# A change to a kernel

A Trainium2 kernel in raw Bass. Each change is traced through the code before it is run; then its result is given, and at the end why.

## The inputs

From the reference program:

~~~python
kernel_name = 'mk_sandwich_d1_jaxref_r8_cb19c7'
~~~

The reference program's inputs, by name, type and shape:

~~~text
L0_attn_x: float32 [4, 1024, 256]
L0_attn_W_DQ: float32 [256, 256]
L0_attn_W_UQ: float32 [256, 256]
L0_attn_W_DKV: float32 [64, 256]
L0_attn_W_UK: float32 [256, 64]
L0_attn_W_UV: float32 [256, 64]
L0_attn_W_O: float32 [256, 256]
L0_attn_b_O: float32 [256]
L0_ffn_SU_ug: float32 [256]
L0_ffn_SU_dp: float32 [1024]
L0_ffn_Wscale_ug: float32 [2048]
L0_ffn_Wscale_dp: float32 [256]
L0_ffn_W_up: float32 [1024, 256]
L0_ffn_W_gate: float32 [1024, 256]
L0_ffn_W_down: float32 [256, 1024]
~~~

## The kernel

This version passes the check below. Parts that the changes do not touch are left out, as marked.

~~~python
from contextlib import ExitStack
import concourse.bass as bass
from concourse import mybir
P = 128
B, N, D = 4, 1024, 256
H, DH = 16, 16
CKV = 64
J = 1024
TT = N // P
CH = 512
NCH = N // CH
TC = CH // P
DT = D // P
JT = J // P
QUAD = 4
QUADS = H // QUAD
VW = DH + 1
FOLDS = (DT * 2 * J // CH, JT // 2)
STRIPS = [(0, 0), (0, 1), (0, 2), (1, 0), (1, 1), (2, 0)]
KS = len(STRIPS) * DH
KM = KS + 3
SA_END, PROJECT_START = 0.70, 0.72
ROOT_STEPS = {"ln1": 2, "lna": 4, "lnx": 4, "lnf": 4}
AHEAD = 98
PARTS = 4
LAST_KEYS = (3, 4)
GATE_PART = DT - 1
KEY_TILES = [0, 1, 2, 3, 7, 6, 5, 4]
EPS = 1e-5
MASKED = -3.0e38
F32 = mybir.dt.float32
BF16 = mybir.dt.bfloat16
ALU = mybir.AluOpType
ACT = mybir.ActivationFunctionType
AX_X = mybir.AxisListType.X
def score_pieces():
    return [(h, qt, k0, min((qt + 1) * P - k0, CH))
            for h in range(QUAD) for qt in range(TT) for k0 in range(0, (qt + 1) * P, CH)]
def maxima(ahead, quad, rings="X"):
    return [("sa", ahead, quad) + piece + (rings[n % len(rings)],)
            for n, piece in enumerate(score_pieces())] + [("mt", ahead, quad)]
def all_maxima(ahead, rings="X"):
    return [step for quad in range(QUADS) for step in maxima(ahead, quad, rings)]
def ring_of(step):
    return step[7] if step[0] == "sa" else RING[step[0]]
def work(step):
    kind = step[0]
    if kind == "sa":
        return 0.42 * step[6], [("DVE", 70 + 1.04 * step[6])]
    if kind == "st":
        keys = (TT - step[2]) * P
        mask = [("Pool", 600)] if step[3] == QUAD - 1 else []
        return 0.42 * keys, [("ACT", 60 + 0.84 * keys)] + mask
    if kind == "pv":
        copy = [("ACT", 480)] if step[2] == LAST_KEYS[step[3]] else []
        return 1.83 * (CH * (step[3] + 1) - max(CH * step[3], step[2] * P)), copy
    if kind in ("gu", "dn") and not ends(step):
        return 860, [("ACT", 480)] if kind == "gu" and step[3] == GATE_PART else []
    if kind == "ln2":
        return 0, ([("DVE", 400), ("Pool", 1900)], [("DVE", 3200), ("Pool", 1900)], [("ACT", 1800)])[step[2]]
    return {
        "gu": (860, [("DVE", 1300)]), "dn": (860, [("ACT", 270), ("DVE", 550), ("Pool", 1500)]),
        "fin": (0, [("ACT", 450), ("Pool", 650)]), "q": (1720, [("ACT", 480), ("DVE", 1050)]),
        "k": (860, [("ACT", 480), ("DVE", 1050)]), "ckv": (1720, [("ACT", 480)]), "v": (860, [("ACT", 480)]),
        "xt": (860, [("ACT", 480)]), "x2t": (860, [("ACT", 480)]), "ln1": (0, [("DVE", 7000)]),
        "ct": (430, [("DVE", 650)]), "cn": (215, [("ACT", 270)]), "wo": (860, [("DVE", 700)]),
        "wq": (3400, [("ACT", 480)]), "wug": (860, [("ACT", 520), ("Pool", 1150)]),
        "wd": (860, [("ACT", 640), ("Pool", 1250)]), "mix": (0, [("DVE", 5500)]), "mt": (200, [("DVE", 1500)]), "stack": (0, []),
    }[kind]
def needs(step):
    kind = step[0]
    if kind == "st" and step[2:] == (KEY_TILES[0], 0) and ("mt", 0, step[1]) in all_maxima(0)[AHEAD:]:
        return [("mt", 0, step[1])]
    if kind == "pv":
        return [("st", step[1], step[2], QUAD - 1)]
    if kind == "sa" and step[1]:
        return [("stack",)]
    if kind in ("q", "ckv"):
        return [("xt", step[-1], c) for c in range(DT)]
    if kind in ("k", "v"):
        return [("ckv", step[-1] if kind == "k" else 2 * step[1] // TC)]
    if kind == "stack":
        return [("k", DT - 1, NCH - 1), ("st", QUADS - 1, KEY_TILES[-1], QUAD - 1)]
    if kind == "ln2":
        return [("wo", TC * step[1] + TC - 1) if step[2] == 0 else ("ln2", step[1], step[2] - 1)]
    if kind == "ct":
        half = step[1] // TC
        return [("pv", QUADS - 1, LAST_KEYS[half], half)]
    if kind == "gu":
        return [("x2t", step[1], c) for c in range(DT)]
    return {
        "xt": [("ln1",)], "wug": [("mix", 0)], "wd": [("mix", 1)],         "cn": [("ct", step[-1])], "wo": [("cn", step[-1])], "x2t": [("ln2", step[1], 2)] if len(step) > 2 else [],
        "dn": [("gu", step[1], JT - 1)] if len(step) > 2 else [], "fin": [("dn",) + step[1:]],
    }.get(kind, [])
LATENCY = 140
DMA_TIME = {"mt": 4000, "stack": 14000}
class Merge:
    def __init__(self):
        self.free = {"PE": 0, "ACT": 0, "DVE": 0, "Pool": 0}
        self.slots = {ring: [0, 0] for ring in "SVX"}
        self.ready, self.more_needs = {}, {}
    def starts(self, step):
        kind, start = step[0], self.free["PE"]
        if kind == "v" and ("pv", QUADS - 1, KEY_TILES[-1], 1) not in self.ready:
            return None
        if kind == "st":
            before = read_before(step[1], step[2])
            if before and ("pv",) + before + (1,) not in self.ready:
                return None
        for other in needs(step) + self.more_needs.get(kind, []):
            if other not in self.ready:
                return None
            start = max(start, self.ready[other] + LATENCY)
        if kind in RING and kind != "pv" and (kind not in ("gu", "dn") or step[3] == 0):
            start = max(start, self.slots[ring_of(step)][0] + LATENCY)
        if kind in ("mt", "xt"):
            start = max(start, self.free["DVE"] + LATENCY)
        return start
    def emit(self, step):
        kind, now = step[0], self.starts(step)
        pe, others = work(step)
        if kind in RING:
            self.free["PE"] = now = now + pe
        for engine, time in others:
            self.free[engine] = now = max(self.free[engine], now + LATENCY) + time
            if kind == "dn" and engine == "ACT":
                free = now
        if kind in RING and kind != "pv" and ends(step):
            slots = self.slots[ring_of(step)]
            slots.pop(0)
            slots.append(free if kind == "dn" else now)
        self.ready[step[:3] if kind in ("gu", "dn") else step] = now + DMA_TIME.get(kind, 0)
    def run(self, main, *sides, carry=None):
        streams = [list(main)] + [list(side[0]) for side in sides] + [carry or []]
        ranks = [0.0] + [side[1] for side in sides] + [0.2]
        spans = [None] + [side[1:] if len(side) == 3 else None for side in sides] + [None]
        total = [sum(map(weight, stream)) for stream in streams]
        done, result = [0.0] * len(streams), []
        while any(streams[:-1]):
            best = None
            for i, stream in enumerate(streams):
                if not stream:
                    continue
                start = self.starts(stream[0])
                if start is None:
                    continue
                ahead = ranks[i]
                if spans[i]:
                    pace = (done[0] / total[0] - spans[i][0]) / (spans[i][1] - spans[i][0])
                    ahead = done[i] / total[i] - pace
                    if streams[0] and ahead > 0:
                        continue
                key = round(max(start - self.free["PE"], 0) / 50), ahead - (stream[0][0] == "st")
                if best is None or key < best[0]:
                    best = key, i
            i = best[1] if best else next(i for i, stream in enumerate(streams) if stream)
            step = streams[i].pop(0)
            done[i] += weight(step)
            self.emit(step)
            result.append(step)
        return result
def weight(step):
    pe, others = work(step)
    return pe + sum(time for _, time in others)
def place_of(kt):
    return KEY_TILES.index(kt)
def probs_half(kt):
    return place_of(kt) % 2
def probs_column(kt, query):
    return query if kt <= TC else query - kt * P
def read_before(quad, kt):
    def columns(k):
        return set(range(probs_column(k, k * P), probs_column(k, N - 1) + 1, P))
    for n in range(TT * quad + place_of(kt) - 1, -1, -1):
        other = n // TT, KEY_TILES[n % TT]
        if probs_half(other[1]) == probs_half(kt) and columns(other[1]) & columns(kt):
            return other
    return None
def attention(quads):
    return ([("st", quad, kt, h) for quad in quads for kt in KEY_TILES for h in range(QUAD)],
            [("pv", quad, kt, half) for quad in quads for kt in KEY_TILES for half in range(kt // TC, 2)])
def project():
    return ([("xt", ch, c) for ch in range(NCH) for c in range(DT)]
            + [("q", dt, ch) for dt in range(DT) for ch in range(NCH)]
            + [("ckv", ch) for ch in range(NCH)]
            + [("k", dt, ch) for dt in range(DT) for ch in range(NCH)])
def values():
    return [("v", n) for n in range(TT // 2)]
def gates(ch):
    return [("gu", ch, jt, part) for jt in range(JT) for part in range(PARTS)]
def down(ch):
    steps = []
    for t in range(TC + 1):
        steps += [("dn", ch, t, part) for part in range(PARTS)] if t < TC else []
        steps += [("fin", ch, t - 1)] if t else []
    return steps
def after_attention():
    steps = []
    for t in range(TT + 2):
        for tag, tile in (("ct", t), ("cn", t - 1), ("wo", t - 2)):
            if 0 <= tile < TT:
                steps.append((tag, tile))
        if t - 2 in (TC - 1, TT - 1):
            steps += [("ln2", (t - 2) // TC, phase) for phase in range(3)]
    return steps
def schedule(segment):
    if segment not in schedules:
        schedules[segment] = make_schedule(segment)
    return schedules[segment]
# ... lines 210 to 217 left out
        for step in steps:
# ... lines 219 to 227 left out
    after = after_attention()
# ... lines 229 to 238 left out
RING = {"st": "S", "sa": "X", "mt": "X", "xt": "X", "q": "X", "ckv": "X", "v": "X", "k": "X",
        "ct": "S", "cn": "X", "wo": "X", "x2t": "X", "gu": "S", "dn": "V", "wq": "X", "wug": "S",
        "wd": "V"}
def ends(step):
    return step[0] not in ("gu", "dn") or step[3] == PARTS - 1
def results(segment):
    gate = [("gate",) + step[1:3] if step[0] == "gu" and step[3] == GATE_PART else step
            for step in schedule(segment)]
    return [step[:3] if step[0] in ("gu", "dn") else step for step in gate if ends(step)]
class PsumTurns:
    def __init__(self):
        self.place, self.count = {}, {}
        for segment in ("first", "body", "last"):
            turn, count = {"S": 0, "V": 0, "X": 0}, {}
            for step in schedule(segment):
                if step[0] == "pv":
                    slot, step = f"V{step[3]}", ("pv", step[1], step[3])
                    if (segment, step) in self.place:
                        continue
                elif step[0] in ("gu", "dn") and step[3]:
                    continue
                elif step[0] in RING:
                    ring = ring_of(step)
                    slot = f"{ring}{turn[ring] % 2}"
                    turn[ring] += 1
                else:
                    continue
                if step[0] in ("gu", "dn"):
                    step = step[:3]
                self.place[segment, step] = slot, count.get(slot, 0)
                count[slot] = count.get(slot, 0) + 1
            self.count[segment] = count
    def of(self, segment, b, *step):
        slot, before = self.place[segment, step]
        if segment != "first":
            before = self.count["first"].get(slot, 0) + before + b * self.count["body"].get(slot, 0)
        return slot, before
LINKS = {"ln1": 1, "mt": 2, "ct": 1, "wo": 1, "gu": 1, "dn": 1}
def links_of(step):
    return (0, 2, 0)[step[2]] if step[0] == "ln2" else LINKS.get(step[0], 0)
class Links:
    def __init__(self):
        self.total = {s: sum(links_of(step) for step in schedule(s) if ends(step))
                      for s in ("first", "body", "last")}
        self.now = 0
    def start(self, segment, b):
        assert segment == "first" or self.now == self.total[self.segment]
        self.segment, self.now = segment, 0
        self.base = 0 if segment == "first" else self.total["first"] + b * self.total["body"]
    def count(self):
        self.now += 1
        return self.base + self.now
def wait_past(engine, semaphore, count):
    if not (isinstance(count, int) and count == 0):
        engine.wait_ge(semaphore, count)
def layer(nc, x, w_dq, w_uq_t, w_dkv_t, w_uk_t, w_uv_t, w_o_t, b_o, su_ug, su_dp, wscale_ug,
          wscale_dp, w_up_t, w_gate_t, w_down_t, hadamard, identity, causal, ones, out):
    turns = PsumTurns()
# ... lines 297 to 299 left out
    q_scratch = nc.dram_tensor("q_scratch", [3, H, DH, N], BF16, kind="Internal")
    k_scratch = nc.dram_tensor("k_scratch", [3, H, DH, N], BF16, kind="Internal")
    with ExitStack() as ctx:
        def sb(name, shape, dt=F32):
            return ctx.enter_context(nc.sbuf_tensor(name, shape, dt))
        def sem(name):
            return ctx.enter_context(nc.semaphore(name))
        psum = {}
        for ring, width in (("S", 2 * CH), ("V", CH), ("X", CH)):
            for i in range(2):
                psum[f"{ring}{i}"] = ctx.enter_context(nc.psum_tensor(f"psum_{ring}{i}", [P, width], F32))
# ... lines 311 to 331 left out
        v_ones = sb("v_ones", [P, TT, H * VW + 16])
        probs = sb("probs", [P, 2, QUAD, N])
        ctx_raw = sb("ctx_raw", [P, QUADS, N])
        ctx_n = sb("ctx_n", [P, 2, D])
        ctx_nT = sb("ctx_nT", [P, 2, D])
        row_max = sb("row_max", [P, QUAD, TT])
        row_max0 = sb("row_max0", [P, QUAD, TT - TC])
        max_rest = sb("max_rest", [QUAD * TT, P])
        max_parts = sb("max_parts", [QUAD * TT, 3, P], BF16)
        rden = sb("rden", [P, 2, H])
        norms = ("ln1", "lna", "lnx", "lnf")
# ... lines 343 to 355 left out
        ffn_raw = spare[:, 4 * CH:5 * CH].rearrange("p (i n) -> p i n", i=2)
        ffn_n = spare[:, 5 * CH:6 * CH].rearrange("p (i n) -> p i n", i=2)
        w_raw = probs[:, 0].rearrange("p h n -> p (h n)").rearrange("p (c j) -> p c j", c=DT)
        w_mix = probs[:, 1].rearrange("p h n -> p (h n)").rearrange("p (c j) -> p c j", c=DT)
        d_mix = [ctx_raw[:, 2 * i:2 * i + 2, :].rearrange("p a n -> p (a n)") for i in range(2)]
        scale_ug = xr[:].rearrange("p t d -> p (t d)")
        scale_dp = ctx_nT[:, 0]
        w_dq_sb = q_stack[:, 0, :].bitcast(F32).rearrange("p (t c) -> p t c", t=DT)
        w_uq_sb = q_stack[:, 1, :].bitcast(F32).rearrange("p (t c) -> p t c", t=DT)
        psum_filled = {s: sem(f"psum_filled_{s}") for s in psum}
        psum_taken = {s: sem(f"psum_taken_{s}") for s in psum}
        proj_loaded = sem("proj_loaded")
        ffn_loaded = sem("ffn_loaded")
        xa_loaded = sem("xa_loaded")
        xr_loaded = sem("xr_loaded")
        out_stored = sem("out_stored")
        pads_ready = sem("pads_ready")
        ones_loaded = sem("ones_loaded")
        w_mixed = sem("w_mixed")
        folded = sem("folded")
        ln1_stats = sem("ln1_stats")
        root_steps = {k: sem(f"root_steps_{k}") for k in norms}
        xn_ready = sem("xn_ready")
        part0_ready = sem("part0_ready")
        part1_ready = sem("part1_ready")
        part2_ready = sem("part2_ready")
        parts_stored = sem("parts_stored")
        stacks_loaded = sem("stacks_loaded")
        row_max_ready = sem("row_max_ready")
        max_parts_ready = sem("max_parts_ready")
        max_loaded = sem("max_loaded")
        masked = sem("masked")
        ln2_stats = sem("ln2_stats")
        x2n_ready = sem("x2n_ready")
        gate_filled = sem("gate_filled")
        tanh_ready = sem("tanh_ready")
        ln3_stats = sem("ln3_stats")
        ffn_ready = sem("ffn_ready")
        out_ready = sem("out_ready")
        dve_done = sem("dve_done")
        started = sem("started")
        block = ctx.enter_context(nc.Block())
        def segments(engine, emit):
            emit("first", -1)
            with engine.Fori(0, B - 1) as b:
                emit("body", b)
            emit("last", B - 1)
        def wait_apart(engine, semaphore, count):
            if not isinstance(count, int):
                engine.compute_val(count)
            engine.wait_ge(started, 1)
            engine.wait_ge(semaphore, count)
        def chunk(ch):
            return slice(CH * ch, CH * (ch + 1))
        @block.sync
        def _(sp):
            sp.dma_start(xa[:], x_tiles[0]).then_inc(xa_loaded, 16)
            sp.dma_start(w_dq_sb, w_dq.rearrange("(t p) c -> p t c", p=P)).then_inc(proj_loaded, 16)
            sp.dma_start(w_uq_sb, w_uq_t.rearrange("(t p) c -> p t c", p=P)).then_inc(proj_loaded, 16)
            sp.dma_start(ident[:], identity).then_inc(proj_loaded, 16)
            sp.wait_ge(pads_ready, 1)
            sp.dma_start(wdkv[:, :, 0:CKV], w_dkv_t.rearrange("(t p) c -> p t c", p=P)).then_inc(proj_loaded, 16)
            sp.dma_start(wuk[0:CKV, :], w_uk_t).then_inc(proj_loaded, 16)
            sp.dma_start(wuv[0:CKV, :], w_uv_t).then_inc(proj_loaded, 16)
            for dst, src in (
                (w_raw[:, :, 0:J], w_up_t.rearrange("(t p) j -> p t j", p=P)),
                (w_raw[:, :, J:2 * J], w_gate_t.rearrange("(t p) j -> p t j", p=P)),
                (d_mix[0].rearrange("p (t c) -> p t c", c=D), w_down_t.rearrange("(t p) c -> p t c", p=P)),
                (hada[:], hadamard), (mask[:], causal),
                (signs_ug[:], su_ug),
                (signs_dp[:], su_dp),
                (scale_ug, wscale_ug.partition_broadcast(P)), (scale_dp, wscale_dp.partition_broadcast(P)),
                (bo[:], b_o.partition_broadcast(P)), (wo[:], w_o_t.rearrange("(t p) c -> p t c", p=P)),
            ):
                sp.dma_start(dst, src).then_inc(ffn_loaded, 16)
            sp.dma_start(k_stack[KS:KM], ones).then_inc(ones_loaded, 16)
            def store_parts(i, which):
                scratch = (q_scratch, k_scratch)[which]
                wait_apart(sp, part2_ready, 8 * i + 4 * which + 4)
                if not (isinstance(i, int) and i == 0):
                    wait_apart(sp, stacks_loaded, 16 * 12 * i)
                for s in range(3):
                    sp.dma_start(scratch[s].rearrange("(t h) p n -> (h p) t n", t=DT), parts[:, s])\
                      .then_inc(parts_stored, 16)
            def load_stack(i, which):
                stack, scratch = ((q_stack, q_scratch), (k_stack, k_scratch))[which]
                sp.wait_ge(parts_stored, 48 * (2 * i + which + 1))
                for s, pair in enumerate(STRIPS):
                    sp.dma_start(stack[DH * s:DH * (s + 1)], scratch[pair[which]].rearrange("h p n -> p h n"))\
                      .then_inc(stacks_loaded, 16)
            def emit(segment, b):
                for step in results(segment):
                    kind = step[0]
                    if kind in ("q", "k") and step[1:] == (DT - 1, NCH - 1):
                        store_parts(b + 1, 0 if kind == "q" else 1)
                        if segment == "first" and kind == "q":
                            load_stack(0, 0)
                    if kind == "stack":
                        if segment == "body":
                            slot, before = turns.of(segment, b, "st", QUADS - 1, KEY_TILES[-1], QUAD - 1)
                            wait_apart(sp, psum_filled[slot], before + 1)
                            load_stack(b + 1, 0)
                        load_stack(b + 1, 1)
                    if kind == "mt":
                        _, ahead, quad = step
                        sp.wait_ge(max_parts_ready, QUADS * (b + ahead) + quad + 1)
                        for j in range(3):
                            row = q_stack[KS + j:KS + j + 1, QUAD * quad:QUAD * (quad + 1), :]
                            sp.dma_start(row.rearrange("o h (t n) -> o (h t) n", n=P), max_parts[:, j, :])\
                              .then_inc(max_loaded, 16)
                    if step == ("st", 0, 0, 0) and segment == "body":
                        slot, before = turns.of(segment, b, *step)
                        wait_apart(sp, psum_filled[slot], before + 1)
                        sp.dma_start(xa[:], x_tiles[b + 1]).then_inc(xa_loaded, 16)
                    if kind == "fin":
                        t = TC * step[1] + step[2]
                        wait_apart(sp, out_ready, b * TT + t + 1)
                        sp.dma_start(out_tiles[b, t], xr[:, t, :]).then_inc(out_stored, 16)
                if segment == "first":
                    sp.wait_ge(folded, FOLDS[0])
                    sp.dma_start(xr[:], x_tiles[0]).then_inc(xr_loaded, 16)
                if segment == "body":
                    wait_apart(sp, out_stored, 16 * TT * (b + 1))
                    sp.dma_start(xr[:], x_tiles[b + 1]).then_inc(xr_loaded, 16)
            segments(sp, emit)
            sp.wait_ge(out_stored, 16 * TT * B)
        @block.gpsimd
        def _(pool):
            nc.gpsimd.memset(minus_half[:], -0.5).then_inc(started, 1)
            nc.gpsimd.memset(zeros[:], 0.0)
# ... lines 486 to 488 left out
            nc.gpsimd.memset(v_ones[:, :, H * VW:], 0.0)
            nc.gpsimd.memset(v_ones[:, :, 0:H * VW].rearrange("p t (h w) -> p t h w", w=VW)[:, :, :, DH:VW], 1.0)\
              .then_inc(pads_ready, 1)
            def root(key, rows, n):
# ... lines 493 to 507 left out
            def emit(segment, b):
                splits = 0
                for step in results(segment):
                    kind = step[0]
                    if kind == "ln1":
                        wait_apart(pool, ln1_stats, b + 2)
                        root("ln1", slice(0, TT), b + 2)
                    if kind in ("wug", "wd"):
                        slot, before = turns.of(segment, b, *step)
                        pool.wait_ge(psum_taken[slot], before + 1)
                    if kind == "wug":
                        w = wug[:, step[1], chunk(step[2])]
                        nc.gpsimd.tensor_tensor(w, w, scale_ug[:, chunk(step[2])], ALU.mult).then_inc(folded, 1)
                    if kind == "wd":
                        for jt in (2 * step[1], 2 * step[1] + 1):
                            last = nc.gpsimd.tensor_tensor(wd[:, jt, :], wd[:, jt, :], scale_dp, ALU.mult)
                        last.then_inc(folded, 1)
                    if kind in ("q", "k"):
                        _, dt, ch = step
                        pool.wait_ge(part1_ready, 8 * (b + 1) + splits + 1)
                        nc.gpsimd.tensor_tensor(parts[:, 2, dt, chunk(ch)], rest[:, splits % 2],
                                                parts[:, 1, dt, chunk(ch)], ALU.subtract).then_inc(part2_ready, 1)
                        splits += 1
                    if kind == "st":
                        _, quad, kt, h = step
                        slot, before = turns.of(segment, b, *step)
                        if h < QUAD - 2:
                            continue
                        wait_apart(pool, psum_taken[slot], before + 1)
                        if h < QUAD - 1:
                            continue
                        column = probs_column(kt, kt * P)
                        tile = probs[:, probs_half(kt), :, column:column + P]
                        nc.gpsimd.affine_select(out=tile, in_=tile, compare_op=ALU.is_ge, fill=0.0, base=0,
                                                pattern=[[0, QUAD], [1, P]], channel_multiplier=-1).then_inc(masked, 1)
                    if kind == "ln2" and step[2] < 2:
                        _, ch, phase = step
                        wait_apart(pool, ln2_stats, b * 2 * NCH + 2 * ch + phase + 1)
                        root(("lna", "lnx")[phase], slice(TC * ch, TC * (ch + 1)), b * NCH + ch + 1)
                    if kind == "dn":
                        t = TC * step[1] + step[2]
                        wait_apart(pool, ln3_stats, b * TT + t + 1)
                        root("lnf", slice(t, t + 1), b * TT + t + 1)
                    if kind == "fin":
                        t = TC * step[1] + step[2]
                        pool.wait_ge(ffn_ready, b * TT + t + 1)
                        nc.gpsimd.tensor_tensor(xr[:, t, :], xr[:, t, :], ffn_n[:, t % 2], ALU.add)\
                          .then_inc(out_ready, 1)
            segments(pool, emit)
        @block.scalar
        def _(act):
            def emit(segment, b):
                splits = 0
                for step in results(segment):
# ... lines 562 to 568 left out
                    if step == ("gate", 0, 0):
                        act.wait_ge(parts_stored, 48 * 2 * (b + 2 if segment == "body" else B))
                    if step == ("cn", 0):
                        act.wait_ge(folded, sum(FOLDS))
                    if kind in ("wq", "xt", "x2t", "q", "k", "ckv", "v", "st", "cn", "dn", "wug", "wd"):
                        act.wait_ge(psum_filled[slot], before + 1)
                    if kind == "wug":
                        _, c, n = step
# ... lines 577 to 601 left out
                    if kind == "st":
                        _, quad, kt, h = step
                        column = probs_column(kt, kt * P)
                        nc.scalar.activation(probs[:, probs_half(kt), h, column:column + N - kt * P],
                                             src[:, kt * P:], ACT.Exp,
                                             scale=DH ** -0.5).then_inc(psum_taken[slot], 1)
                    if kind == "pv" and step[2] == LAST_KEYS[step[3]]:
                        _, quad, _, half = step
                        slot, before = turns.of(segment, b, "pv", quad, half)
                        act.wait_ge(psum_filled[slot], before + 1)
                        nc.scalar.activation(ctx_raw[:, quad, chunk(half)], psum[slot][:], ACT.Copy)\
                          .then_inc(psum_taken[slot], 1)
# ... lines 614 to 616 left out
                    if kind == "gate":
                        _, ch, jt = step
                        src = psum[turns.of(segment, b, "gu", ch, jt)[0]]
                        act.wait_ge(gate_filled, b * NCH * JT + JT * ch + jt + 1)
                        nc.scalar.activation(tanh_g[:, jt % 2], src[:, 0:CH], ACT.Tanh, scale=0.5)\
                          .then_inc(tanh_ready, 1)
                    if kind == "ln2" and step[2] == 2:
                        ch = step[1]
                        act.wait_ge(root_steps["lnx"], ROOT_STEPS["lnx"] * (b * NCH + ch + 1))
                        for t in range(TC * ch, TC * (ch + 1)):
                            last = nc.scalar.activation(y[:, t, :], xr[:, t, :], ACT.Identity,
# ... lines 628 to 644 left out
        def _(dve):
            def moments(key, tile, source):
                return nc.vector.bn_stats(stats[key][:, tile, :], source)
            def aggregate(key, tile):
                return nc.vector.bn_aggr(mv[key][:, tile, :], stats[key][:, tile, :])
            def normalise(dst, source, key, t):
                return nc.vector.tensor_scalar(dst, source, mv[key][:, t, 0:1], rstd[key][:, t:t + 1],
                                               ALU.subtract, ALU.mult)
            def emit(segment, b):
                links.start(segment, b)
                splits = 0
                for step in results(segment):
                    kind = step[0]
                    if kind in ("sa", "mt", "q", "k", "ct", "wo", "gu", "dn"):
                        slot, before = turns.of(segment, b, *step)
                        src = psum[slot]
                        if kind == "sa":
                            wait_apart(dve, psum_filled[slot], before + 1)
                        elif kind not in ("mt", "q", "k", "dn"):
                            dve.wait_ge(psum_filled[slot], before + 1)
                    if kind == "sa":
                        _, _, quad, h, qt, k0, keys, _ = step
# ... lines 667 to 669 left out
                        else:
                            nc.vector.tensor_tensor_reduce(src[:, 0:keys], src[:, 0:keys], mask[:, CH - keys:CH],
                                                           1.0, MASKED, ALU.add, ALU.max,
                                                           row_max[:, h, qt:qt + 1]).then_inc(psum_taken[slot], 1)
                            last_piece = slot, before
                    if kind == "mt":
                        _, ahead, quad = step
                        dve.wait_ge(psum_taken[last_piece[0]], last_piece[1] + 1)
                        nc.vector.tensor_tensor(row_max[:, :, TC:TT], row_max[:, :, TC:TT], row_max0[:], ALU.max)\
                          .then_inc(row_max_ready, 1)
                        dve.wait_ge(psum_filled[slot], before + 1)
                        wait_past(dve, max_loaded, 48 * (QUADS * (b + ahead) + quad))
                        done = links.count()
                        nc.vector.tensor_scalar(max_parts[:, 0, :], src[0:QUAD * TT, 0:P], -1.0, None, ALU.mult)\
# ... lines 684 to 721 left out
                    if kind == "ct":
                        t = step[1]
                        heads = src[:, 0:CH].rearrange("p (h w) -> p h w", h=H)
                        done = links.count()
                        nc.vector.reciprocal(rden[:, t % 2, :], heads[:, :, DH]).then_inc(dve_done, 1)
                        dve.wait_ge(dve_done, done)
                        if t > 1:
                            other, uses = turns.of(segment, b, "cn", t - 2)
                            dve.wait_ge(psum_filled[other], uses + 1)
                        nc.vector.tensor_tensor(ctx_n[:, t % 2].rearrange("p (h w) -> p h w", h=H), heads[:, :, 0:DH],
                                                rden[:, t % 2, :].unsqueeze(2).broadcast_to((P, H, DH)), ALU.mult)\
# ... lines 733 to 745 left out
                    if kind == "ln2" and step[2] == 1:
                        ch = step[1]
                        tiles = range(TC * ch, TC * (ch + 1))
                        dve.wait_ge(root_steps["lna"], ROOT_STEPS["lna"] * (b * NCH + ch) + 2)
                        dve.wait_ge(xr_loaded, 16 * (b + 1))
                        for t in tiles:
# ... lines 752 to 765 left out
                    if kind == "gu":
                        _, ch, jt = step
                        dve.wait_ge(tanh_ready, b * NCH * JT + JT * ch + jt + 1)
                        done = links.count()
                        nc.vector.scalar_tensor_tensor(out=gated[:, jt % 2], in0=tanh_g[:, jt % 2], scalar=1.0,
# ... lines 771 to 773 left out
                        nc.vector.tensor_tensor(hT[ch][:, jt, :], gated[:, jt % 2], src[:, CH:2 * CH], ALU.mult)\
                          .then_inc(psum_taken[slot], 1)
                    if kind == "dn":
                        t = TC * step[1] + step[2]
                        wait_apart(dve, psum_taken[slot], before + 1)
# ... lines 779 to 799 left out
        def _(pe):
            def emit(segment, b):
                for step in schedule(segment):
                    kind = step[0]
                    if kind in RING:
                        part = step[3] if kind in ("gu", "dn") else 0
                        step = step[:3] if kind in ("gu", "dn") else step
                        slot, before = turns.of(segment, b, *step)
                        dst = psum[slot]
                        if kind != "mt" and part == 0:
                            wait_past(pe, psum_taken[slot], before)
                    if kind == "wq":
                        pe.wait_ge(proj_loaded, 16 * 6)
                        for ct in range(DT):
                            for t in range(DT):
                                last = nc.tensor.matmul(dst[:, D * ct:D * (ct + 1)], w_dq_sb[:, t, P * ct:P * (ct + 1)],
                                                        w_uq_sb[:, t, :], start=(t == 0), stop=(t == DT - 1))
                        last.then_inc(psum_filled[slot], 1)
                    if kind == "xt":
                        _, ch, c = step
                        pe.wait_ge(xn_ready, b + 2)
                        for t in range(TC):
                            last = nc.tensor.transpose(dst[:, P * t:P * (t + 1)],
                                                       xa[:, TC * ch + t, P * c:P * (c + 1)], ident[:])
                        last.then_inc(psum_filled[slot], 1)
                    if kind in ("q", "ckv"):
                        dt, ch = (step[1], step[2]) if kind == "q" else (0, step[1])
                        wait_taken(segment, b, slot, *(("xt", ch, c) for c in range(DT)))
                        if (kind, dt, ch) == ("q", 0, 0) and segment == "first":
                            wait_taken(segment, b, slot, ("wq",))
                        for c in range(DT):
                            w = wq[:, c, P * dt:P * (dt + 1)] if kind == "q" else wdkv[:, c, :]
                            last = nc.tensor.matmul(dst[:], w, xT[:, c, chunk(ch)], start=(c == 0), stop=(c == DT - 1))
                        last.then_inc(psum_filled[slot], 1)
                    if kind == "v":
                        n = step[1]
                        wait_taken(segment, b, slot, ("ckv", 2 * n // TC))
                        for i in range(2):
                            t = 2 * n + i
                            last = nc.tensor.matmul(dst[:, D * i:D * (i + 1)], ckvT[:, P * t:P * (t + 1)], wuv[:],
                                                    start=True, stop=True)
                        last.then_inc(psum_filled[slot], 1)
                    if kind == "k":
                        _, dt, ch = step
                        wait_taken(segment, b, slot, ("ckv", ch))
                        nc.tensor.matmul(dst[:], wuk[:, P * dt:P * (dt + 1)], ckvT[:, chunk(ch)], start=True, stop=True)\
                          .then_inc(psum_filled[slot], 1)
                    if kind == "sa":
                        _, ahead, quad, h, qt, k0, keys, _ = step
                        head = QUAD * quad + h
                        if (quad, h, qt, k0) == (0, 0, 0, 0):
                            pe.wait_ge(stacks_loaded, 16 * 12 * (b + ahead + 1))
                        nc.tensor.matmul(dst[:, 0:keys], q_stack[0:KS, head, P * qt:P * (qt + 1)],
                                         k_stack[0:KS, head, k0:k0 + keys], start=True, stop=True)\
                          .then_inc(psum_filled[slot], 1)
                    if kind == "mt":
                        _, ahead, quad = step
                        pe.wait_ge(row_max_ready, QUADS * (b + ahead) + quad + 1)
                        wait_past(pe, psum_taken[slot], before)
                        nc.tensor.transpose(dst[0:QUAD * TT, 0:P], row_max[:].rearrange("p h t -> p (h t)"), ident[:])\
                          .then_inc(psum_filled[slot], 1)
                    if kind == "st":
                        _, quad, kt, h = step
                        head = QUAD * quad + h
                        if (kt, h) == (0, 0):
                            pe.wait_ge(max_loaded, 48 * (QUADS * b + quad + 1))
                        for q0 in range(kt * P // CH * CH, N, CH):
                            cols = slice(max(q0, kt * P), q0 + CH)
                            last = nc.tensor.matmul(dst[:, cols], k_stack[0:KM, head, P * kt:P * (kt + 1)],
                                                    q_stack[0:KM, head, cols], start=True, stop=True)
                        last.then_inc(psum_filled[slot], 1)
                    if kind == "pv":
                        _, quad, kt, half = step
                        slot, before = turns.of(segment, b, "pv", quad, half)
                        if kt == 0:
                            wait_past(pe, psum_taken[slot], before)
                        pe.wait_ge(masked, (b * QUADS + quad) * TT + place_of(kt) + 1)
                        q0 = max(CH * half, kt * P)
                        columns = slice(probs_column(kt, q0), probs_column(kt, CH * (half + 1)))
                        last_keys = kt == LAST_KEYS[half]
                        for h in range(QUAD):
                            col = VW * (QUAD * quad + h)
                            last = nc.tensor.matmul(psum[slot][32 * h:32 * (h + 1), q0 - CH * half:CH],
                                                    v_ones[:, kt, col:col + 32], probs[:, probs_half(kt), h, columns],
                                                    start=(kt == 0), stop=last_keys, skip_group_check=True)
                        if last_keys:
                            last.then_inc(psum_filled[slot], 1)
                    if kind == "ct":
                        t = step[1]
                        if t % TC == 0:
                            wait_taken(segment, b, slot, ("pv", QUADS - 1, t // TC))
                        for quad in range(QUADS):
                            last = nc.tensor.transpose(dst[:, P * quad:P * (quad + 1)],
                                                       ctx_raw[:, quad, P * t:P * (t + 1)], ident[:])
                        last.then_inc(psum_filled[slot], 1)
                    if kind == "cn":
                        t = step[1]
                        wait_taken(segment, b, slot, ("ct", t))
                        for c in range(DT):
                            last = nc.tensor.transpose(dst[:, P * c:P * (c + 1)], ctx_n[:, t % 2, P * c:P * (c + 1)],
                                                       ident[:])
                        last.then_inc(psum_filled[slot], 1)
                    if kind == "wo":
                        t = step[1]
                        wait_taken(segment, b, slot, ("cn", t))
                        for c in range(DT):
                            last = nc.tensor.matmul(dst[:, 0:D], ctx_nT[:, t % 2, P * c:P * (c + 1)], wo[:, c, :],
                                                    start=(c == 0), stop=(c == DT - 1))
                        last.then_inc(psum_filled[slot], 1)
                    if kind == "x2t":
                        _, ch, c = step
                        pe.wait_ge(x2n_ready, b * NCH + ch + 1)
                        for t in range(TC):
                            last = nc.tensor.transpose(dst[:, P * t:P * (t + 1)], y[:, TC * ch + t, P * c:P * (c + 1)],
                                                       ident[:])
                        last.then_inc(psum_filled[slot], 1)
                    if kind == "gu":
                        _, ch, jt = step
                        if (ch, jt, part) == (0, 0, 0):
                            pe.wait_ge(folded, sum(FOLDS))
                        if part == 0:
                            wait_taken(segment, b, slot, *(("x2t", ch, c) for c in range(DT)))
# ... lines 922 to 927 left out
                        if part == PARTS - 1:
                            last.then_inc(psum_filled[slot], 1)
                    if kind == "dn":
                        _, ch, t = step
                        if part == 0:
                            wait_taken(segment, b, slot, ("gu", ch, JT - 1))
                        for jt in range(JT // PARTS * part, JT // PARTS * (part + 1)):
                            last = nc.tensor.matmul(dst[:, 0:D], hT[ch][:, jt, P * t:P * (t + 1)], wd[:, jt, :],
                                                    start=(jt == 0), stop=(jt == JT - 1))
                        if part == PARTS - 1:
                            last.then_inc(psum_filled[slot], 1)
                    if kind in ("wug", "wd"):
                        if step == ("wug", 0, 0):
                            pe.wait_ge(ffn_loaded, 16 * 11)
                        pe.wait_ge(w_mixed, 1 if kind == "wug" else 4)
                        rhs = w_mix[:, step[1], chunk(step[2])] if kind == "wug" else d_mix[1][:, chunk(step[1])]
                        nc.tensor.matmul(dst[:, 0:CH], hada[:], rhs, start=True, stop=True).then_inc(psum_filled[slot], 1)
                if segment == "first":
                    pe.wait_ge(ones_loaded, 16)
                    pe.wait_ge(pads_ready, 2)
            def wait_taken(segment, b, own, *steps):
                places = dict(turns.of(segment, b, *step) for step in steps)
                for slot, before in places.items():
                    if slot != own:
                        pe.wait_ge(psum_taken[slot], before + 1)
            segments(pe, emit)
def kernel(**inputs):
# ... lines 955 to 974 left out
    args = [nc.dram_tensor(k, v.shape, mybir.dt.from_np(v.dtype), kind="ExternalInput").ap()
            for k, v in arrays.items()]
    args.append(nc.dram_tensor("out", (B, N, D), F32, kind="ExternalOutput").ap())
# ... lines 978 to 981 left out
~~~

## The check

Each version is built for the chip and then run in the instruction-level simulator with its race detector on. The run must end, and the outputs must be finite and agree with the reference within bounds. A version can fail by a data race, a semaphore race, a deadlock, NaN or inf, wrong values, a read of memory that it has not written, or a refusal by the build. The simulator fills memory that was never written with NaN and refuses most reads of bytes that still belong to an earlier tile.

## Change 1, to the kernel above

~~~diff
--- before.py
+++ after.py
@@ -18,6 +18,7 @@
 FOLDS = (DT * 2 * J // CH, JT // 2)
 STRIPS = [(0, 0), (0, 1), (0, 2), (1, 0), (1, 1), (2, 0)]
 KS = len(STRIPS) * DH
+STACK_LOADS = 4 * len(STRIPS)
 KM = KS + 3
 SA_END, PROJECT_START = 0.70, 0.72
 ROOT_STEPS = {"ln1": 2, "lna": 4, "lnx": 4, "lnf": 4}
@@ -74,7 +75,7 @@
     if kind == "pv":
         return [("st", step[1], step[2], QUAD - 1)]
     if kind == "sa" and step[1]:
-        return [("stack",)]
+        return ["stacks"]
     if kind in ("q", "ckv"):
         return [("xt", step[-1], c) for c in range(DT)]
     if kind in ("k", "v"):
@@ -93,7 +94,7 @@
         "dn": [("gu", step[1], JT - 1)] if len(step) > 2 else [], "fin": [("dn",) + step[1:]],
     }.get(kind, [])
 LATENCY = 140
-DMA_TIME = {"mt": 4000, "stack": 14000}
+DMA_TIME = {"mt": 4000, "k": 15000}
 class Merge:
     def __init__(self):
         self.free = {"PE": 0, "ACT": 0, "DVE": 0, "Pool": 0}
@@ -129,7 +130,9 @@
             slots = self.slots[ring_of(step)]
             slots.pop(0)
             slots.append(free if kind == "dn" else now)
-        self.ready[step[:3] if kind in ("gu", "dn") else step] = now + DMA_TIME.get(kind, 0)
+        self.ready[step[:3] if kind in ("gu", "dn") else step] = now + DMA_TIME["mt"] * (kind == "mt")
+        if step == ("k", DT - 1, NCH - 1):
+            self.ready["stacks"] = now + DMA_TIME["k"]
     def run(self, main, *sides, carry=None):
         streams = [list(main)] + [list(side[0]) for side in sides] + [carry or []]
         ranks = [0.0] + [side[1] for side in sides] + [0.2]
@@ -433,29 +436,33 @@
                 scratch = (q_scratch, k_scratch)[which]
                 wait_apart(sp, part2_ready, 8 * i + 4 * which + 4)
                 if not (isinstance(i, int) and i == 0):
-                    wait_apart(sp, stacks_loaded, 16 * 12 * i)
+                    wait_apart(sp, stacks_loaded, 16 * STACK_LOADS * i)
                 for s in range(3):
                     sp.dma_start(scratch[s].rearrange("(t h) p n -> (h p) t n", t=DT), parts[:, s])\
                       .then_inc(parts_stored, 16)
-            def load_stack(i, which):
+            def load_stack(i, which, heads):
                 stack, scratch = ((q_stack, q_scratch), (k_stack, k_scratch))[which]
                 sp.wait_ge(parts_stored, 48 * (2 * i + which + 1))
                 for s, pair in enumerate(STRIPS):
-                    sp.dma_start(stack[DH * s:DH * (s + 1)], scratch[pair[which]].rearrange("h p n -> p h n"))\
-                      .then_inc(stacks_loaded, 16)
+                    sp.dma_start(stack[DH * s:DH * (s + 1), heads],
+                                 scratch[pair[which]][heads].rearrange("h p n -> p h n")).then_inc(stacks_loaded, 16)
+            def after_scores(segment, b, *step):
+                if segment == "body":
+                    slot, before = turns.of(segment, b, "st", *step)
+                    wait_apart(sp, psum_filled[slot], before + 1)
+            early, late = slice(0, H - QUAD), slice(H - QUAD, H)
             def emit(segment, b):
                 for step in results(segment):
                     kind = step[0]
                     if kind in ("q", "k") and step[1:] == (DT - 1, NCH - 1):
-                        store_parts(b + 1, 0 if kind == "q" else 1)
-                        if segment == "first" and kind == "q":
-                            load_stack(0, 0)
+                        which = 0 if kind == "q" else 1
+                        store_parts(b + 1, which)
+                        after_scores(segment, b, QUADS - 1, KEY_TILES[0], 0)
+                        load_stack(b + 1, which, early)
                     if kind == "stack":
-                        if segment == "body":
-                            slot, before = turns.of(segment, b, "st", QUADS - 1, KEY_TILES[-1], QUAD - 1)
-                            wait_apart(sp, psum_filled[slot], before + 1)
-                            load_stack(b + 1, 0)
-                        load_stack(b + 1, 1)
+                        after_scores(segment, b, QUADS - 1, KEY_TILES[-1], QUAD - 1)
+                        for which in range(2):
+                            load_stack(b + 1, which, late)
                     if kind == "mt":
                         _, ahead, quad = step
                         sp.wait_ge(max_parts_ready, QUADS * (b + ahead) + quad + 1)
@@ -847,8 +854,9 @@
                     if kind == "sa":
                         _, ahead, quad, h, qt, k0, keys, _ = step
                         head = QUAD * quad + h
-                        if (quad, h, qt, k0) == (0, 0, 0, 0):
-                            pe.wait_ge(stacks_loaded, 16 * 12 * (b + ahead + 1))
+                        if (h, qt, k0) == (0, 0, 0) and quad in (0, QUADS - 1):
+                            share = STACK_LOADS // 2 if quad == 0 else STACK_LOADS
+                            pe.wait_ge(stacks_loaded, 16 * (STACK_LOADS * (b + ahead) + share))
                         nc.tensor.matmul(dst[:, 0:keys], q_stack[0:KS, head, P * qt:P * (qt + 1)],
                                          k_stack[0:KS, head, k0:k0 + keys], start=True, stop=True)\
                           .then_inc(psum_filled[slot], 1)
~~~

### Trace

1. Hunks in order.
   - `STACK_LOADS = 4 * len(STRIPS)` is 24.
   - `needs` for `sa` with ahead 1 becomes `["stacks"]`.
   - `DMA_TIME` and `emit` of `Merge` set `ready["stacks"]` 15000 after the last `k`. These only shape the schedule.
   - `store_parts` waits `stacks_loaded` at 16*24*i.
   - `load_stack` takes a head slice: `early` is heads 0..11, `late` is heads 12..15, six DMAs per call.
   - `after_scores` waits on `psum_filled` of an `st`, in the body only.
   - The `q`/`k` branch loads early heads; the `stack` branch loads late heads for both tensors.
   - PE waits at quad 0 for half the loads and at quad 3 for all.

2. Shapes. `scratch[pair[which]][heads]` is [12,16,1024] or [4,16,1024], and `h p n -> p h n` gives [16,12,1024] or [16,4,1024]. The destination `stack[16s:16s+16, heads]` matches, with partitions on dim 0. Six strips times four calls are 24 DMAs per batch, and each adds 16. So the total per batch is 384, and `16 * STACK_LOADS * i` agrees. No new memory is taken.

3. Are the stack bytes free when the early load overwrites them in the body? `after_scores(segment, b, QUADS - 1, KEY_TILES[0], 0)` waits until `st` (3,0,0) has filled its PSUM slot. The Trainium skill's TensorE page states that matmuls start and complete in program order. The `st` and the current-batch `sa` of quads 0..2 come earlier on PE by the attention order and by the `mt` that precedes each quad. Heads 0..11 are therefore no longer read. Late heads wait for `st` (3,4,3), the last key tile of the last quad, which covers quad 3. The `mt` rows sit on partitions KS..KM, and these loads write 0..KS only.

4. Can SP block itself? It now stops at the last `q` until `st` (3,0,0) fills. That `st` needs `max_loaded` at 48*(4b+4), whose DMAs SP issues at `mt` (0,3). A quad has 48 pieces and one `mt`, 49 steps, so AHEAD = 98 covers quads 0 and 1, leaving `mt` (0,2) and (0,3) for the body. `SA_END` 0.70 lies before `PROJECT_START` 0.72, so `mt` (0,3) is meant to stand before the projections. `make_schedule` is partly left out, so the exact order is not visible; the constants favour no cycle.

5. `store_parts` for `k` of batch i waits for 384*i while six early `q` loads of the same batch may be in flight. The same SP program has already passed that value in `store_parts` for `q`, before those loads were issued. The wait is already met then, so it adds nothing ambiguous. `parts` is shared by `q` and `k`, and `load_stack` for early `q` waits on `parts_stored` before SP goes on to store `k`. That order is sound.

6. Now the half-count wait, with numbers in segment `first` (b = -1). At the last `q`, SP stores three parts, `after_scores` does nothing because `segment == "body"` is false, and six early `q` loads are issued. At the last `k`, SP stores three parts, waits `parts_stored` >= 96 and issues six early `k` loads. These twelve bring `stacks_loaded` to 192 when all have landed. At `stack`, `after_scores` again does nothing, and `load_stack(0, 0, late)` and `load_stack(0, 1, late)` wait only for `parts_stored` 48 and 96, both already met. Twelve more DMAs go out on the same semaphore.

7. PE at `sa` (ahead 1, quad 0, first piece) waits `16 * (24 * (-1 + 1) + 12)` = 192. Must those 192 come from the early loads? After `stack` 24 DMAs have been issued on this semaphore, worth 384. Late loads move four heads where early ones move twelve, so they are shorter. For example, eleven early loads and one late load also give 192, with one early strip still missing.

8. Does the single SP queue close this? The Trainium skill's DMA page says completion is not FIFO per issuing engine, and warns that a wait on a semaphore shared by two DMAs in flight can pass on the later one's increments. So the queue does not order them. The other possible closure is that PE passes its wait before late loads are issued. In `first` nothing on SP waits on PE between the last `k` and `stack`, unless an `mt` step for ahead 1 stands between them in `results`, whose `max_parts_ready` wait would order it. The schedule lines are partly left out. However, `("stack",)` was the prior requirement of every `sa` with ahead 1, so the unchanged stream had it available before that `sa`, and nothing in the diff moves it behind `mt` (1,0).

9. The body: late loads wait for `st` (3,4,3). If `sa` (1,0,...) is emitted on PE before that `st`, the half wait precedes the late issue and is clean. If it comes later, the ambiguity of step 7 repeats at 384*(b+1)+192. `needs` now asks only for `"stacks"`, and the lines that fix the order are left out. No printed wait guarantees the good one.

10. The old code never had this: PE waited for `16 * 12 * (b + ahead + 1)`, every load issued for the batch, and the next batch's loads came behind `store_parts`, which waits for the full count. The new quad 3 wait for 384 per batch keeps that full form. Quad 1 leans on the half wait of quad 0, so a wrong pass there would let PE read heads 0..7 before they land.

11. Weighing: shapes, total counts and the overwriting of old heads hold; a cycle on SP looks unlikely. The fault met first is the 192 wait in `first`, which late-load increments can satisfy. It is a semaphore hazard, with a data race on `q_stack`/`k_stack` behind it. Forecast: the race detector should refuse the wait on `stacks_loaded`. The remaining doubt is the unseen place of `stack` in the first schedule.

Verdict before the run: it fails with a semaphore race (chance of passing: 17 in 100).

### Result

The version failed with a semaphore race.

~~~text
SemaphoreRace: PE (I-4819) waits for semaphore $131 stacks_loaded >= 192, which can be met by SP (I-78) (incremented it to 16), SP (I-79) (incremented it to 32), SP (I-80) (incremented it to 48), SP (I-81) (incremented it to 64), SP (I-82) (incremented it to 80), SP (I-83) (incremented it to 96), SP (I-90) (incremented it to 112), SP (I-91) (incremented it to 128), SP (I-92) (incremented it to 144), SP (I-93) (incremented it to 160), SP (I-94) (incremented it to 176), SP (I-95) (incremented it to 192) and also by SP (I-78) (incremented it to 16), SP (I-79) (incremented it to 32), SP (I-80) (incremented it to 48), SP (I-81) (incremented it to 64), SP (I-82) (incremented it to 80), SP (I-83) (incremented it to 96), SP (I-104) (incremented it to 304), SP (I-105) (incremented it to 320), SP (I-106) (incremented it to 336), SP (I-107) (incremented it to 352), SP (I-108) (incremented it to 368
~~~

## Trying a fix

Step 7 found it: PE I-4819 waits for 192, counting early q loads I-78 to I-83 and early k loads I-90 to I-95. Late k loads from I-104 can replace the latter, and the message is cut at I-108. Late loads need their own semaphore.

~~~diff
--- before.py
+++ after.py
@@ -19,5 +19,5 @@
 STRIPS = [(0, 0), (0, 1), (0, 2), (1, 0), (1, 1), (2, 0)]
 KS = len(STRIPS) * DH
-STACK_LOADS = 4 * len(STRIPS)
+STACK_LOADS = 2 * len(STRIPS)
 KM = KS + 3
 SA_END, PROJECT_START = 0.70, 0.72
@@ -385,4 +385,5 @@
         parts_stored = sem("parts_stored")
         stacks_loaded = sem("stacks_loaded")
+        late_loaded = sem("late_loaded")
         row_max_ready = sem("row_max_ready")
         max_parts_ready = sem("max_parts_ready")
@@ -438,18 +439,20 @@
                 if not (isinstance(i, int) and i == 0):
                     wait_apart(sp, stacks_loaded, 16 * STACK_LOADS * i)
+                    wait_apart(sp, late_loaded, 16 * STACK_LOADS * i)
                 for s in range(3):
                     sp.dma_start(scratch[s].rearrange("(t h) p n -> (h p) t n", t=DT), parts[:, s])\
                       .then_inc(parts_stored, 16)
-            def load_stack(i, which, heads):
+            def load_stack(i, which, share):
+                heads, loaded = share
                 stack, scratch = ((q_stack, q_scratch), (k_stack, k_scratch))[which]
                 sp.wait_ge(parts_stored, 48 * (2 * i + which + 1))
                 for s, pair in enumerate(STRIPS):
                     sp.dma_start(stack[DH * s:DH * (s + 1), heads],
-                                 scratch[pair[which]][heads].rearrange("h p n -> p h n")).then_inc(stacks_loaded, 16)
+                                 scratch[pair[which]][heads].rearrange("h p n -> p h n")).then_inc(loaded, 16)
             def after_scores(segment, b, *step):
                 if segment == "body":
                     slot, before = turns.of(segment, b, "st", *step)
                     wait_apart(sp, psum_filled[slot], before + 1)
-            early, late = slice(0, H - QUAD), slice(H - QUAD, H)
+            early, late = (slice(0, H - QUAD), stacks_loaded), (slice(H - QUAD, H), late_loaded)
             def emit(segment, b):
                 for step in results(segment):
@@ -856,6 +859,6 @@
                         head = QUAD * quad + h
                         if (h, qt, k0) == (0, 0, 0) and quad in (0, QUADS - 1):
-                            share = STACK_LOADS // 2 if quad == 0 else STACK_LOADS
-                            pe.wait_ge(stacks_loaded, 16 * (STACK_LOADS * (b + ahead) + share))
+                            loaded = stacks_loaded if quad == 0 else late_loaded
+                            pe.wait_ge(loaded, 16 * STACK_LOADS * (b + ahead + 1))
                         nc.tensor.matmul(dst[:, 0:keys], q_stack[0:KS, head, P * qt:P * (qt + 1)],
                                          k_stack[0:KS, head, k0:k0 + keys], start=True, stop=True)\
~~~

Each semaphore now gains 192 per batch, and each PE wait names every increment issued on its semaphore for that batch. The next batch's loads follow the two full waits in store_parts, so they cannot fill an earlier count. One semaphore is added and no SBUF. The main risk is the partly hidden schedule: SP's new wait for st (3,0,0) could close a cycle, or a second hazard could appear in the body. Chance of passing: 77 in 100.

The patched version passed the check.

The pass bears out the cause. The patch cures the fault and adds no more order than needed: early and late loads still run apart, each counted in full. It costs one more semaphore, and the two waits in `store_parts` were not tested alone. The forecast's "SP's new wait for st (3,0,0)" came with change 1, not with the patch, and closed no cycle in the simulator. The patched version was not run on a chip.

## Why change 1 failed

The deciding rule is in the Trainium skill's page on DMA: two DMAs in flight that share a semaphore can let a wait pass early, since each runs on up to 16 DMA engines that finish independently, and the later DMA's first increments fill the count. A chip could therefore read heads 0 to 7 of `k_stack` before they land (not run). Before the change, PE waited for all 12 loads of the batch, so no load of that batch was left over to stand in for another.

The trace in hindsight. Steps 6 to 8 decided it: the partial count, the twelve later loads on the same semaphore, and the page's completion rule.

Steps 5 and 10 hold: the `k` store's wait was already met when SP passed the `q` store, and the quad 3 wait covers all 24 loads of 16.

Step 7 is right that the count can be met too early, but its example of eleven whole early loads and one whole late load is not how a chip would get there. Every one of these loads has 16 partitions outermost on both sides, so it runs on 16 DMA engines, and on each engine an increment lands only after that engine's earlier writes. The 192 is met early when some engines have gone on to late loads while another still owes writes of the early ones.

Step 8 is weak in its ground for "nothing in the diff moves it behind `mt` (1,0)": the diff replaces the need, `("stack",)`, that it names. The message shows that no order closed the wait in the failing version.

Step 4 leaned on the left-out `make_schedule`. The patched version keeps the same `after_scores` waits and ends, which settles in the simulator that SP does not block itself there. Step 9's order in the body stays open for the failing version.

To carry over. When one batch of DMA loads is split so that a consumer waits for only part of it, check whether the later part's increments on the same semaphore can reach that partial count while earlier loads are still in flight.
